# A change to a kernel

A Trainium2 kernel in raw Bass. Each change is traced through the code before it is run; then its result is given, and at the end why.

## The inputs

From the reference program:

~~~python
kernel_name = 'mk_adj_preln_d2_adj_r2_4a18cd'
_drawn_inputs = setup_inputs
def setup_inputs(seed: int=0):
    np.random.seed(seed)
    _w = jnp.asarray
    def _rec_inputs():
        import jax
        import jax.numpy as jnp
        _gk = jax.random.key(seed)
        x = -0.0005207 + 1.001 * jax.random.normal(jax.random.fold_in(_gk, 1), (2048, 256), jnp.float32)
        _w = (1.0 + jnp.arange(2048, dtype=jnp.float32)) ** (-0.5)
        _w = _w / _w.mean()
        _pij = jnp.clip(0.0078125 * _w[:, None] * _w[None, :], 0.0, 1.0)
        _a = jax.random.uniform(jax.random.fold_in(_gk, 2), (2048, 2048)) < _pij
        _af = _a.astype(jnp.float32)
        adj = _af
        return (x, adj)
    x, adj = _rec_inputs()
    def _L0_gnn_setup():
        import jax, jax.numpy as jnp
        import numpy as np
        N = 2048
        INPUT_DIM = 256
        KEY_DIM = 64
        OUT_DIM = 256
        N_HEADS = 8
        IDENTITY_BIAS = 0.01
        MASK_VAL = 1e+16
        def _xavier(key, shape, gain=np.sqrt(2.0)):
            std = gain * np.sqrt(2.0 / (shape[-2] + shape[-1]))
            return jax.random.normal(key, shape, dtype=jnp.float32) * np.float32(std)
        key = jax.random.key(seed)
        kx, ka, kk, kq, kv, ko = jax.random.split(key, 6)
        node_matrix = jax.random.normal(kx, (N, INPUT_DIM), dtype=jnp.float32)
        adjacency_matrix = jax.random.bernoulli(ka, 0.01, (N, N)).astype(jnp.float32)
        Wks = _xavier(kk, (N_HEADS, INPUT_DIM, KEY_DIM))
        Wqs = _xavier(kq, (N_HEADS, INPUT_DIM, KEY_DIM))
        Wvs = _xavier(kv, (N_HEADS, INPUT_DIM, KEY_DIM))
        Wo = _xavier(ko, (N_HEADS, KEY_DIM, OUT_DIM))
        return {'node_matrix': node_matrix, 'adjacency_matrix': adjacency_matrix, 'Wks': Wks, 'Wqs': Wqs, 'Wvs': Wvs, 'Wo': Wo}
    _L0_gnn_all = _L0_gnn_setup()
    _L0_gnn_in = {k: v for k, v in _L0_gnn_all.items() if k in ('Wks', 'Wqs', 'Wvs', 'Wo')}
    del _L0_gnn_all
    def _L1_gnn_setup():
        import jax, jax.numpy as jnp
        import numpy as np
        EPS = 1e-08
        key = jax.random.key(seed)
        k1, k2, k3, k4 = jax.random.split(key, 4)
        N, IN, OUT = (4096, 256, 256)
        x = jax.random.normal(k1, (N, IN), dtype=jnp.float32)
        adj = jax.random.uniform(k2, (N, N), dtype=jnp.float32)
        W = jax.random.normal(k3, (OUT, IN), dtype=jnp.float32) * (1.0 / np.sqrt(IN))
        b = jax.random.normal(k4, (OUT,), dtype=jnp.float32) * 0.01
        return {'x': x, 'adj': adj, 'W': W, 'b': b}
    _L1_gnn_all = _L1_gnn_setup()
    _L1_gnn_in = {k: v for k, v in _L1_gnn_all.items() if k in ('W', 'b')}
    del _L1_gnn_all
    return {'x': x, 'adj': adj, 'L0_gnn_Wks': _L0_gnn_in['Wks'], 'L0_gnn_Wqs': _L0_gnn_in['Wqs'], 'L0_gnn_Wvs': _L0_gnn_in['Wvs'], 'L0_gnn_Wo': _L0_gnn_in['Wo'], 'L1_gnn_W': _L1_gnn_in['W'], 'L1_gnn_b': _L1_gnn_in['b']}
def setup_inputs(seed=0):
    import zlib
    import numpy as np
    out = dict(_drawn_inputs(seed))
    spreads = {}
    factors = {'L1_gnn_b': 8.0}
    for name, (base, spread) in spreads.items():
        noise = np.random.default_rng([zlib.crc32(name.encode()), seed]).standard_normal(out[name].shape)
        drawn = base * np.exp(spread * noise) if base else spread * noise
        out[name] = jnp.asarray(drawn.astype(out[name].dtype))
    for name, factor in factors.items():
        out[name] = (out[name] * factor).astype(out[name].dtype)
    return out
~~~

## The kernel

This version passes the check below. Parts that the changes do not touch are left out, as marked.

~~~python
import concourse.bass as bass
from concourse import mybir
from contextlib import ExitStack
LAG = 3
LAG_BUFS = 4
LEAD = 3
PIECES = (1.3, 1.3, 0.65, 0.65)
AHEAD = (1.3, 7.8, 14.3, 20.8)
SPACING = 0.99
def place_jobs(jobs, steps):
    places, at = [], 0.0
    for _ in range(steps):
# ... lines 13 to 17 left out
    for n, job in enumerate(jobs):
# ... lines 19 to 34 left out
def adj_preln_kernel(nc, x, adj, Wks, Wqs, Wvs, Wo, W1, b1, out):
    fp32 = mybir.dt.float32
    fp16 = mybir.dt.float16
# ... lines 38 to 40 left out
    N, D = x.shape
    H, _, KD = Wqs.shape
    P = 128
    NT = N // P
    KT = D // P
    HK = H * KD
    CT = HK // P
    QB = 512
    NB = N // QB
    TB = QB // P
    MP = NT // 2
    ST = NB * MP
    HALF = 1024
    LN_EPS, DEG_EPS = 1e-5, 1e-8
    BIG = float(2 ** 53)
    MASK_STEP, DIAG_EPS = mask_constants()
    WS = 64.0
    VW = 2 * KD + 1
    JOBS = aux_jobs(NB, TB, N // HALF)
    NJ = len(JOBS) + 1
    POS = {job: i for i, job in enumerate(JOBS)}
    CROW_LAST = ("crow", NB // 2 - 1)
    PERIOD = JOBS[:LEAD] + [CROW_LAST] + JOBS[LEAD:]
    def job(h, kind, i):
        if (kind, i) == CROW_LAST:
            return (h + 1) * NJ + (LEAD - 1 if not (isinstance(h, int) and h == H - 1) else -1)
        n = POS[(kind, i)]
        if isinstance(h, int) and h == 0:
# ... lines 69 to 74 stand in the diff
        lo, hi = jobs[0], jobs[-1] + 1
        if JOBS[lo - 1][0] == "crow" and lo > 0:
            lo -= 1
        if JOBS[hi - 1:hi] and t == NT:
            hi = len(JOBS)
        mine = JOBS[lo:hi]
# ... lines 81 to 84 left out
    def lo_count(h, s):
        mine = sum(pool_step(k) for k in range(s + 1))
        total = sum(pool_step(k) for k in range(ST))
        return h * (ST - total) + (s + 1 - mine), h * total + mine
# ... lines 89 to 91 left out
    mask_dram = nc.dram_tensor("mask_rows", (NT, P, N), bf16, kind="Internal").ap()
    ctx = ExitStack()
    with ctx:
# ... lines 95 to 98 left out
        def sem(name):
            return ctx.enter_context(nc.semaphore(name))
        mask_T = sb("mask_T", [P, NT, N], bf16)
        mask_row = sb("mask_row", [P, 2, N], bf16)
        packs = sb("packs", [P, 2, 4, N], fp16)
        split_hi = sb("split_hi", [P, HALF], fp16)
        split_lo = sb("split_lo", [P, HALF], fp16)
        values = sb("values", [P, 2, NT, VW], fp16)
# ... lines 107 to 109 left out
        work = sb("work", [P, 6 * 1024], fp32)
        heads_out = sb("heads_out", [P, NT, HK], fp32)
        junk = sb("junk", [P, HALF], bf16)
        id32 = sb("id32", [P, P], fp32)
        id16 = sb("id16", [P, P], fp16)
        idb = sb("idb", [P, P], bf16)
# ... lines 116 to 122 left out
        stats = sb("stats", [P, NT, 6], fp32)
        mv = sb("mv", [P, NT, 2], fp32)
        ve = sb("ve", [P, NT], fp32)
        root = sb("root", [P, NT], fp32)
        rstd = sb("rstd", [P, NT], fp32)
        newton = sb("newton", [P, NT], fp32)
        shift = sb("shift", [P, NT], fp32)
        deg = sb("deg", [P, NT], fp32)
        deg_root = sb("deg_root", [P, NT], fp32)
        dis = sb("dis", [P, NT], fp32)
        adj_diag = sb("adj_diag", [P, NT], fp32)
# ... lines 134 to 144 left out
        heads_flat = heads_out[:, :, :].rearrange("p t c -> p (t c)")
        rows_in = heads_flat[:, 0:NA * N].rearrange("p (b m) -> p b m", b=NA)
        wv_in = heads_flat[:, NA * N:NA * N + KT * HK].rearrange("p (t c) -> p t c", t=KT)
        NM = 6
        mask_packs = packs[:, 1, :, :].bitcast(bf16)
        def mask_buf(t):
            return mask_packs[:, t % NM, :] if t % NM < 4 else mask_row[:, t % NM - 4, :]
# ... lines 152 to 155 left out
        wo = late[:, 0:CT * D].rearrange("p (c d) -> p c d", d=D)
        w1_in = late[:, CT * D:(CT + KT) * D].rearrange("p (t d) -> p t d", d=D)
        bias = late[:, (CT + KT) * D:(CT + KT + 1) * D]
        w1T = wv[:, :, :, :].rearrange("p a t c -> p (a t c)").bitcast(fp32)[:, 0:KT * D]\
            .rearrange("p (t d) -> p t d", d=D)
        x2 = packs[:, 0, :, :].rearrange("p a n -> p (a n)").bitcast(fp32)\
# ... lines 162 to 178 stand in the diff
        x_parts = [sem(f"x_parts{i}") for i in range(4)]
        rows_loaded = [sem(f"rows_loaded{i}") for i in range(NA)]
        mask_loaded = [sem(f"mask_loaded{i}") for i in range(2)]
        mask_stored = [sem(f"mask_stored{i}") for i in range(NM)]
        x_again = sem("x_again")
        out_stored = sem("out_stored")
# ... lines 185 to 191 stand in the diff
        norm_done = sem("norm_done")
        tr_done = sem("tr_done")
        tr_hi = sem("tr_hi")
        tr_used = sem("tr_used")
# ... lines 196 to 204 left out
        aux_done = sem("aux_done")
# ... lines 206 to 209 left out
        scores_ready = sem("scores_ready")
        exp_done = sem("exp_done")
        hi_done = sem("hi_done")
        lo_dve = sem("lo_dve")
# ... lines 214 to 220 stand in the diff
        x2_done = sem("x2_done")
        g_norm = sem("g_norm")
        g_hi = sem("g_hi")
        g_ready = sem("g_ready")
        adjT_ready = sem("adjT_ready")
        x2b_ready = sem("x2b_ready")
        agg_done = sem("agg_done")
        agg_ready = sem("agg_ready")
        y_done = sem("y_done")
        y_ready = sem("y_ready")
# ... lines 231 to 233 left out
        def _(sp):
            for i in range(4):
                part = slice(i * NT // 4, (i + 1) * NT // 4)
                sp.dma_start(x_in[:, part, :], x_rows[:, part, :]).then_inc(x_parts[i], 16)
# ... lines 238 to 256 left out
            sp.wait_ge(aux_done, 2 * job(0, "max", 2 * NT - 1) + 2)
            def mask_rows(h):
                for t in range(NT):
                    if t >= 2:
                        sp.wait_ge(aux_done, 2 * job(h, "max", 2 * t - 3) + 2)
                    elif not (isinstance(h, int) and h == 1):
                        sp.wait_ge(aux_done, 2 * job(h - 1, "max", 2 * (NT + t) - 3) + 2)
                    sp.dma_start(mask_row[:, t % 2, :], mask_dram[t]).then_inc(mask_loaded[t % 2], 16)
# ... lines 265 to 268 left out
            sp.wait_ge(scores_ready, (H - 1) * ST)
            sp.dma_start(x2, x_rows).then_inc(x_again, 16)
            sp.wait_ge(aux_done, 2 * job(H - 1, "max", 0) + 2)
            sp.dma_start(wo, Wo.rearrange("h k d -> (h k) d").rearrange("(c p) d -> p c d", p=P))\
                .then_inc(late_loaded, 16)
            sp.dma_start(w1_in, W1.rearrange("(t p) d -> p t d", p=P)).then_inc(late_loaded, 16)
            sp.dma_start(bias, b1.rearrange("(a d) -> a d", a=1).to_broadcast([P, D])).then_inc(late_loaded, 16)
            for t in range(NT):
                sp.wait_ge(y_ready, t + 1)
                sp.dma_start(out_rows[:, t, :], x2[:, t, :]).then_inc(out_stored, 16)
            sp.wait_ge(out_stored, 16 * NT)
        @block.gpsimd
        def _(pool):
            g = nc.gpsimd
            g.memset(id32[:, :], 0.0).then_inc(order_pool, 1)
            g.memset(diag_floor[:, :], -BIG).then_inc(order_pool, 1)
            pool.wait_ge(order_pool, 2)
            g.affine_select(out=id32[:, :], in_=id32[:, :], compare_op=ALU.not_equal, fill=1.0,
                            base=0, pattern=[[-1, P]], channel_multiplier=1).then_inc(consts, 1)
            g.affine_select(out=diag_floor[:, :], in_=diag_floor[:, :], compare_op=ALU.not_equal,
                            fill=DIAG_EPS, base=0, pattern=[[-1, P]], channel_multiplier=1).then_inc(consts, 1)
            pool.wait_ge(consts, 2)
# ... lines 291 to 298 stand in the diff
            masks_stored(pool)
            pool.wait_ge(maskT_filled, NT)
            pool.wait_ge(aux_done, 2 * job(0, "max", 2 * NT - 1) + 2)
            g.memset(packs[64:65, 1, 1, :], -1.0).then_inc(order_pool, 1)
            pool.wait_ge(order_pool, 3)
            low_parts(0)
# ... lines 305 to 311 stand in the diff
                rows = x2[:, b * TB:(b + 1) * TB, :]
                g.tensor_tensor(rows, rows, bias.rearrange("p (o d) -> p o d", o=1).to_broadcast([P, TB, D]),
                                ALU.add).then_inc(x2b_ready, 1)
        @block.scalar
        def _(act):
            a = nc.scalar
            for half in range(2):
                cols = slice(half * NT // 2, (half + 1) * NT // 2)
                act.wait_ge(var_ready, half + 1)
                a.activation(root[:, cols], ve[:, cols], ACT.Sqrt).then_inc(root_ready, 1)
            def raw_mask(t):
                act.wait_ge(rows_loaded[t % NA], 16 * (t // NA + 1))
                if t >= NM:
                    act.wait_ge(mask_stored[t % NM], 16 * (t // NM))
                    act.wait_ge(maskT_filled, t - NM + 1)
                    act.wait_ge(aux_done, 2 * job(0, "max", 2 * (t - NM) + 1) + 2)
                a.activation(mask_buf(t)[:, :], rows_in[:, t % NA, :], ACT.Copy, scale=BIG, bias=-BIG,
                             accum_out=deg[:, t:t + 1]).then_inc(mask_raw, 1)
            def keep_mask_T(t):
                act.wait_ge(maskT_filled, t + 1)
                a.activation(mask_T[:, 0:MP, t * P:(t + 1) * P],
                             sc_bf(t)[:, 0:HALF].rearrange("p (m q) -> p m q", q=P), ACT.Copy).then_inc(maskT_act, 1)
            for t in range(NT):
                if t % 8 == 0:
                    act.wait_ge(rstd_ready, t // 8 + 1)
                last = a.activation(h_in[:, t, :], x_in[:, t, :], ACT.Relu,
                                    bias=shift[:, t:t + 1], scale=rstd[:, t:t + 1])
                if t % 8 == 7:
                    last.then_inc(norm_done, 1)
            for g in range(2 * KT):
                half, t = g // KT, g % KT
                act.wait_ge(tr_done, g + 1)
                a.activation(hT[:, 0, t, half * HALF:(half + 1) * HALF], group_ps(g), ACT.Copy).then_inc(tr_hi, 1)
# ... lines 345 to 351 left out
            def probabilities(h, first):
                for s in range(ST):
                    n = h * ST + s
                    act.wait_ge(scores_ready, n + 1)
                    if not first or s >= 2:
                        ps = s - 2 if s >= 2 else s - 2 + ST
# ... lines 358 to 362 left out
                    a.activation(prob(s), sc_flat(s), ACT.Exp).then_inc(exp_done, 1)
                    if not first or s >= LAG_BUFS:
                        act.wait_ge(pv_done, n - LAG_BUFS + 1)
                    act.wait_ge(exp_done, n + 1)
                    a.activation(prob_hi(s), prob(s), ACT.Copy).then_inc(hi_done, 1)
            probabilities(0, True)
            with act.Fori(0, (H - 2) // 2) as i:
# ... lines 370 to 409 stand in the diff
            chain = {"base": 0, "n": 0}
            def link(ins):
                chain["n"] += 1
                return ins.then_inc(order_dve, 1)
            def settle():
                dve.wait_ge(order_dve, chain["base"] + chain["n"])
            def newton_rsqrt(y, r, value, w):
                link(v.reciprocal(y, r))
                settle()
                link(v.tensor_tensor(w, y, y, ALU.mult))
                settle()
                link(v.tensor_tensor(w, w, value, ALU.mult))
                settle()
                link(v.tensor_scalar(w, w, -0.5, 1.5, ALU.mult, ALU.add))
                settle()
                link(v.tensor_tensor(y, y, w, ALU.mult))
                settle()
# ... lines 427 to 429 left out
            for half in range(2):
                cols = slice(half * NT // 2, (half + 1) * NT // 2)
# ... lines 432 to 439 left out
                v.tensor_scalar(ve[:, cols], mv[:, cols, 1], LN_EPS, None, ALU.add).then_inc(var_ready, 1)
                dve.wait_ge(root_ready, half + 1)
                newton_rsqrt(rstd[:, cols], root[:, cols], ve[:, cols], newton[:, cols])
                v.scalar_tensor_tensor(out=shift[:, cols], in0=mv[:, cols, 0], scalar=-1.0, in1=rstd[:, cols],
                                       op0=ALU.mult, op1=ALU.mult).then_inc(rstd_ready, 1)
            dve.wait_ge(w_loaded, 16 * 3 * KT)
            for src, dst, q in ((wqk_in[:, :, :, 0:KD], wqk[:, :, :, :, 0:KD], True),
                                (wqk_in[:, :, :, KD:2 * KD], wqk[:, :, :, :, KD:2 * KD], False),
                                (wv_in, wv[:, :, :, :], False)):
                scale = WS * KD ** -0.5 if q else WS
# ... lines 450 to 455 left out
            dve.sem_inc(w_split, 1)
            for g in range(2 * KT):
                half, t = g // KT, g % KT
                cols = slice(half * HALF, (half + 1) * HALF)
                dve.wait_ge(tr_hi, g + 1)
                v.tensor_tensor(hT[:, 1, t, cols], group_ps(g), hT[:, 0, t, cols], ALU.subtract).then_inc(tr_used, 1)
            def drain(h, kind, i, par, in_loop, masks_here=False):
# ... lines 463 to 494 left out
                elif kind == "max":
# ... lines 496 to 499 left out
                    for c in range(2):
                        quarter = 2 * half + c
                        dve.wait_ge(aux_ready, 2 * n + 1 + c)
                        if in_loop:
                            dve.sem_inc(max_begun, 1)
                        v.tensor_tensor_reduce(out=junk[:, c * QB:(c + 1) * QB], in0=aux_ps[:, c, :],
                                               in1=rows[:, quarter * QB:(quarter + 1) * QB],
                                               scale=1.0, scalar=-3e38, op0=ALU.add, op1=ALU.max,
                                               accum_out=cmax[:, par, t, quarter:quarter + 1]).then_inc(aux_done, 1)
                    if i % (4 * TB) == 4 * TB - 1:
                        tiles = slice(i // (4 * TB) * 2 * TB, (i // (4 * TB) + 1) * 2 * TB)
                        dve.wait_ge(aux_done, 2 * n + 2)
                        v.tensor_reduce(out=c16[:, par, tiles], in_=cmax[:, par, tiles, :],
                                        axis=mybir.AxisListType.X, op=ALU.max).then_inc(c_ready, 1)
                else:
                    dve.wait_ge(aux_ready, 2 * n + 2)
                    v.tensor_copy(qB(par)[64:65, i * HALF:(i + 1) * HALF], aux_flat[0:1, :]).then_inc(aux_done, 2)
            dve.wait_ge(consts, NC)
            def finish_mask(t):
                blk = mask_buf(t)[:, t * P:(t + 1) * P]
# ... lines 520 to 526 left out
                v.tensor_tensor(blk, blk, diag_floor[:, :], ALU.max).then_inc(mask_built, 1)
# ... lines 528 to 547 left out
            def evacuate(h, b):
                settle()
                link(v.reciprocal(o_rec[:, :], acc[:, :, 2 * KD]))
                link(v.tensor_copy(o_lo[:, :, :], acc[:, :, 0:KD]))
                settle()
                v.tensor_tensor(o_sum[:, :, :], acc[:, :, KD:2 * KD], o_lo[:, :, :], ALU.add).then_inc(acc_used, 1)
                dve.wait_ge(acc_used, NB * h + b + 1)
# ... lines 555 to 560 stand in the diff
                if not first:
                    chain["base"], chain["n"] = LINKS * h + (links0 - 3), 0
                def low(hh, st):
                    if not pool_step(st):
                        dve.wait_ge(hi_done, hh * ST + st + 1)
                        v.tensor_tensor(prob_lo(st), prob(st), prob_hi(st), ALU.subtract).then_inc(lo_dve, 1)
                def drains(slot):
                    for kind, i in at_slot[slot]:
                        if (kind, i) == CROW_LAST:
                            drain(h, kind, i, par, True)
                        elif not last:
# ... lines 572 to 587 stand in the diff
                    want = LINKS - (3 if first else 0)
                    assert chain["n"] - (links0 if first else 0) == want, (chain["n"], want)
            period(0, 0, True, False)
            with dve.Fori(0, (H - 2) // 2) as i:
# ... lines 592 to 655 stand in the diff
            m = nc.tensor
            pe.wait_ge(consts, NC)
            for g in range(2 * KT):
# ... lines 659 to 661 left out
                for u in range(8):
                    last = m.transpose(group_ps(g)[:, u * P:(u + 1) * P], h_in[:, half * 8 + u, t * P:(t + 1) * P],
                                       id32[:, :])
                last.then_inc(tr_done, 1)
            pe.wait_ge(w_split, 1)
            pe.wait_ge(tr_used, 2 * KT)
            TERMS = ((0, 0), (1, 0), (0, 1))
            def fill(h, kind, i, par, in_loop):
                n = job(h, kind, i)
                if kind == "max" and i == 0:
                    pe.wait_ge(packs_ready, 2 * h + 2)
                if kind == "crow":
                    pe.wait_ge(c_ready, NB // 2 * h + i + 1)
                def bank(c):
                    if in_loop or n >= 1:
                        pe.wait_ge(aux_done, 2 * n - 1 + c)
                if kind == "proj":
                    for c in range(2):
                        bank(c)
                        if in_loop:
                            pe.sem_inc(proj_begun, 1)
                        cols = slice(i * HALF + c * QB, i * HALF + (c + 1) * QB)
                        steps = [(t, wp, hp) for t in range(KT) for wp, hp in TERMS]
                        for k, (t, wp, hp) in enumerate(steps):
                            weights = wqk[:, wp, t, :, :].rearrange("p h c -> p (h c)")
                            last = m.matmul(aux_ps[:, c, :], weights[:, bass.ds(h * 2 * KD, 2 * KD)],
                                            hT[:, hp, t, cols], start=(k == 0), stop=(k == len(steps) - 1))
                        last.then_inc(aux_ready, 1)
                elif kind == "value":
                    bank(1)
                    for u in range(NT):
                        steps = [(t, wp, hp) for t in range(KT) for wp, hp in TERMS]
                        for k, (t, wp, hp) in enumerate(steps):
                            last = m.matmul(aux_flat[:, u * KD:(u + 1) * KD], hT[:, hp, t, u * P:(u + 1) * P],
                                            wv[:, wp, t, bass.ds(h * KD, KD)],
                                            start=(k == 0), stop=(k == len(steps) - 1))
                    last.then_inc(aux_ready, 2)
# ... lines 699 to 705 left out
                else:
                    bank(1)
                    for u in range(2 * TB):
                        t = i * 2 * TB + u
                        last = m.matmul(aux_flat[0:1, u * P:(u + 1) * P], c16[:, par, t:t + 1],
                                        id16[:, :], start=True, stop=True)
                    last.then_inc(aux_ready, 2)
            def transpose_mask(t):
# ... lines 714 to 717 left out
                for u in range(NT):
                    last = m.transpose(sc_bf(t)[:, u * P:(u + 1) * P], mask_buf(t)[:, u * P:(u + 1) * P],
                                       idb[:, :])
                last.then_inc(maskT_filled, 1)
# ... lines 722 to 734 left out
            def scores(h, s, par, first, a):
                b, pair = s // MP, s % MP
                if s % (2 * MP) == 0 and a == 0:
                    pe.wait_ge(aux_done, 2 * job(h, "crow", b // 2) + 2)
                if a == 0 and (not first or s >= 2):
                    pe.wait_ge(exp_done, h * ST + s - 1)
# ... lines 741 to 746 left out
                last = m.matmul(dst, mask_id[:, :], mask_T[:, t, q], start=False, stop=True)
                if a == 1:
                    last.then_inc(scores_ready, 1)
            def weigh(h, s, par, first, a):
                b, pair = s // MP, s % MP
# ... lines 752 to 756 left out
                if pair == 0 and a == 0 and not (first and b == 0):
                    pe.wait_ge(acc_used, NB * h + b)
                t = 2 * pair + a
                for u in range(TB):
                    cols = slice(a * QB + u * P, a * QB + (u + 1) * P)
                    m.matmul(acc[:, u, 0:VW], prob_hi(s)[:, cols], values[:, par, t, :],
                             start=(t == 0 and u % 2 == 0), stop=False, skip_group_check=True)
                    last = m.matmul(acc[:, u, KD:VW], prob_lo(s)[:, cols], values[:, par, t, KD:VW],
# ... lines 765 to 770 stand in the diff
                        if (kind, i) == CROW_LAST:
                            fill(h, kind, i, par, True)
                        elif not last:
                            fill(h + 1, kind, i, 1 - par, True)
                for s in range(ST):
# ... lines 776 to 781 stand in the diff
                        elif not first:
                            weigh(h - 1, ST + s - LAG, 1 - par, False, a)
                        fills(4 * s + 2 + a)
            period(0, 0, True, False)
            with pe.Fori(0, (H - 2) // 2) as i:
# ... lines 787 to 795 stand in the diff
                for u in range(KT):
                    last = m.transpose(scores_ps[0][:, 1, t * D + u * P:t * D + (u + 1) * P],
# ... lines 798 to 848 stand in the diff
    for i in range(1024):
        step = 1 + i / 1024
        want = 0.01 / step
# ... lines 852 to 856 left out
        if best is None or miss < best[0]:
# ... lines 858 to 880 left out
~~~

## The check

Each version is built for the chip and then run in the instruction-level simulator with its race detector on. The run must end, and the outputs must be finite and agree with the reference within bounds. A version can fail by a data race, a semaphore race, a deadlock, NaN or inf, wrong values, a read of memory that it has not written, or a refusal by the build. The simulator fills memory that was never written with NaN and refuses most reads of bytes that still belong to an earlier tile.

## Change 1, to the kernel above

~~~diff
--- before.py
+++ after.py
@@ -69,6 +69,15 @@
             return n
         return h * NJ + n - (n < LEAD)
     at_slot = place_jobs(PERIOD, ST)
+    def out_step(t):
+        return MP + LAG + 1 + 2 * t
+    IN_LOOP = (ST - MP - LAG - 1) // 2
+    def out_tile(s):
+        t = (s - out_step(0)) // 2
+        return t if s >= out_step(0) and s % 2 == out_step(0) % 2 and t < NT else None
+    RESTORE = {8: [(0, 0), (0, 1)], 10: [(0, 2), (0, 3)], 20: [(1, 0)], 22: [(1, 1)], 24: [(1, 2)],
+               26: [(1, 3)], 28: [(2, 0)], 30: [(2, 1)]}
+    RESTORE_LATE = [(2, 2), (2, 3)] + [(3, k) for k in range(NT // TB)]
     def head0_jobs(t):
         first = 0 if t == 3 else 2 * (t - 1)
         jobs = [n for n, (kind, i) in enumerate(JOBS) if kind == "max" and first <= i < 2 * t]
@@ -162,17 +171,27 @@
             .rearrange("p (t d) -> p t d", d=D)
         g_split = hT[:, :, :, :].rearrange("p a b n -> p (a b n)")\
             .rearrange("p (t a d) -> p t a d", a=2, d=D)
-        def ot_sb(t): return work[:, 2048 + 512 * (t % 2):2560 + 512 * (t % 2)]
+        wo_parts = mask_row[:, 0, :].bitcast(fp16).rearrange("p (a c d) -> p a c d", a=2, d=D)
+        even_values = values[:, 0, :, :].rearrange("p t c -> p (t c)")
+        def o_parts(t): return even_values[:, 2 * HK * (t % 2):2 * HK * (t % 2 + 1)]
+        def ot_sb(t): return (split_hi if t % 2 == 0 else split_lo)[:, :]
         def g_f(g): return work[:, 1024 * (g % 2):1024 * (g % 2) + 1024]
-        def agg_sb(b): return work[:, 1024 * (b % 2):1024 * (b % 2) + 1024]
+        def agg_sb(b): return work[:, 1024 * b + 2048:1024 * b + 3072]
         scores_ps = [pb(f"scores_ps{i}", [P, 2, QB], fp32) for i in range(2)]
         aux_ps = pb("aux_ps", [P, 2, QB], fp32)
         acc_ps = pb("acc_ps", [P, 2, QB], fp32)
         acc = acc_ps[:, :, :].rearrange("p b (j c) -> p (b j) c", c=QB // 2)
         aux_flat = aux_ps[:, :, :].rearrange("p b c -> p (b c)")
+        acc_flat = acc_ps[:, :, :].rearrange("p b c -> p (b c)")
+        ot_ps = aux_ps[:, 0, :].bitcast(fp16)
+        def wo_ps(t): return aux_ps[:, 1, D * (t % 2):D * (t % 2 + 1)]
         def sc_flat(i): return scores_ps[i % 2][:, :, :].rearrange("p b c -> p (b c)")
         def group_ps(g):
-            return (sc_flat(0), sc_flat(1), aux_flat, acc_ps[:, :, :].rearrange("p b c -> p (b c)"))[g]
+            return (sc_flat(0), sc_flat(1), aux_flat, acc_flat)[g]
+        def agg_ps(b):
+            return (scores_ps[0], scores_ps[1], aux_ps, acc_ps)[b][:, :, :]
+        def y_ps(t):
+            return sc_flat(t // TB % 2)[:, t % TB * D:(t % TB + 1) * D]
         def sc_bf(i): return sc_flat(i).bitcast(bf16)
         w_loaded = sem("w_loaded")
         late_loaded = sem("late_loaded")
@@ -185,7 +204,6 @@
         consts = sem("consts")
         order_dve = sem("order_dve")
         order_pool = sem("order_pool")
-        order_act = sem("order_act")
         var_ready = sem("var_ready")
         root_ready = sem("root_ready")
         rstd_ready = sem("rstd_ready")
@@ -214,7 +232,9 @@
         lo_pool = sem("lo_pool")
         pv_done = sem("pv_done")
         acc_used = sem("acc_used")
-        heads_done = sem("heads_done")
+        wo_split = sem("wo_split")
+        o_hi_ready = sem("o_hi_ready")
+        o_lo_ready = sem("o_lo_ready")
         ot_filled = sem("ot_filled")
         ot_ready = sem("ot_ready")
         wo_done = sem("wo_done")
@@ -291,8 +311,13 @@
             g.tensor_copy(id16[:, :], id32[:, :]).then_inc(consts, 1)
             g.tensor_copy(idb[:, :], id32[:, :]).then_inc(consts, 1)
             g.tensor_scalar(mask_id[:, :], id32[:, :], MASK_STEP, None, ALU.mult).then_inc(consts, 1)
-            def low_parts(h):
+            def low_parts(h, last=False):
                 for s in range(ST):
+                    t = out_tile(s + 1)
+                    if last and t is not None:
+                        pool.wait_ge(o_hi_ready, t + 1)
+                        g.tensor_tensor(o_parts(t)[:, HK:2 * HK], heads_out[:, t, :], o_parts(t)[:, 0:HK],
+                                        ALU.subtract).then_inc(o_lo_ready, 1)
                     if pool_step(s):
                         pool.wait_ge(hi_done, h * ST + s + 1)
                         g.tensor_tensor(prob_lo(s), prob(s), prob_hi(s), ALU.subtract).then_inc(lo_pool, 1)
@@ -305,7 +330,7 @@
             with pool.Fori(0, (H - 2) // 2) as i:
                 low_parts(2 * i + 1)
                 low_parts(2 * i + 2)
-            low_parts(H - 1)
+            low_parts(H - 1, True)
             pool.wait_ge(late_loaded, 48)
             for b in range(NB):
                 pool.wait_ge(g_norm, b + 1)
@@ -370,40 +395,47 @@
                 probabilities(2 * i + 1, False)
                 probabilities(2 * i + 2, False)
             probabilities(H - 1, False)
+            def keep_heads_T(t):
+                act.wait_ge(ot_filled, t + 1)
+                act.wait_ge(wo_done, t - 1)
+                a.activation(ot_sb(t), ot_ps, ACT.Copy).then_inc(ot_ready, 1)
+            def block_roots(n, first, end):
+                cols = slice(first * TB, end * TB)
+                act.wait_ge(var_ready, 4 + n)
+                a.activation(root[:, cols], ve[:, cols], ACT.Sqrt).then_inc(root_ready, 1)
+            def normalise(n, b):
+                act.wait_ge(rstd_ready, 3 + n)
+                if b >= 2:
+                    act.wait_ge(g_ready, b - 1)
+                for u in range(TB):
+                    k = b * TB + u
+                    last = a.activation(g_f(b)[:, u * D:(u + 1) * D], x2[:, k, :], ACT.Relu,
+                                        bias=shift[:, k:k + 1], scale=rstd[:, k:k + 1])
+                last.then_inc(g_norm, 1)
+                act.wait_ge(g_norm, b + 1)
+                a.activation(g_split[:, b * TB:(b + 1) * TB, 0, :],
+                             g_f(b).rearrange("p (t d) -> p t d", d=D), ACT.Copy).then_inc(g_hi, 1)
             act.wait_ge(var_ready, 3)
-            a.activation(deg_root[:, :], dis[:, :], ACT.Sqrt).then_inc(root_ready, 1)
-            act.wait_ge(pv_done, H * ST)
+            a.activation(deg_root[:, :], deg[:, :], ACT.Sqrt).then_inc(root_ready, 1)
+            block_roots(0, 0, 2)
+            keep_heads_T(IN_LOOP)
+            keep_heads_T(IN_LOOP + 1)
             act.wait_ge(w1_tr, 1)
             a.activation(w1T.rearrange("p a b -> p (a b)"), scores_ps[0][:, 1, :], ACT.Copy).then_inc(w1_used, 1)
-            for t in range(NT):
-                act.wait_ge(ot_filled, t + 1)
-                if t >= 2:
-                    act.wait_ge(wo_done, t - 1)
-                a.activation(ot_sb(t), scores_ps[t % 2][:, 0, :], ACT.Copy).then_inc(ot_ready, 1)
-                if t % TB == TB - 1:
-                    b = t // TB
-                    act.wait_ge(var_ready, 4 + b)
-                    a.activation(root[:, b * TB:t + 1], ve[:, b * TB:t + 1], ACT.Sqrt).then_inc(root_ready, 1)
-                if t % TB == 2 and t > TB or t == NT - 1:
-                    for b in ([t // TB - 1] if t < NT - 1 else [NB - 1]):
-                        act.wait_ge(rstd_ready, 3 + b)
-                        if b >= 2:
-                            act.wait_ge(g_ready, b - 1)
-                        for u in range(TB):
-                            k = b * TB + u
-                            last = a.activation(g_f(b)[:, u * D:(u + 1) * D], x2[:, k, :], ACT.Relu,
-                                                bias=shift[:, k:k + 1], scale=rstd[:, k:k + 1])
-                        last.then_inc(g_norm, 1)
-                        act.wait_ge(g_norm, b + 1)
-                        a.activation(g_split[:, b * TB:(b + 1) * TB, 0, :],
-                                     g_f(b).rearrange("p (t d) -> p t d", d=D), ACT.Copy).then_inc(g_hi, 1)
+            act.wait_ge(pv_done, H * ST)
+            normalise(0, 0)
+            keep_heads_T(NT - 4)
+            normalise(0, 1)
+            block_roots(1, 2, 3)
+            keep_heads_T(NT - 3)
+            keep_heads_T(NT - 2)
+            normalise(1, 2)
+            keep_heads_T(NT - 1)
+            block_roots(2, 3, 4)
+            normalise(2, 3)
             for b in range(NB):
                 act.wait_ge(agg_done, b + 1)
-                if b < 2:
-                    act.wait_ge(g_ready, NB)
-                else:
-                    act.wait_ge(y_done, TB * (b - 1))
-                a.activation(agg_sb(b), sc_flat(b), ACT.Copy).then_inc(agg_ready, 1)
+                a.activation(agg_sb(b), agg_ps(b).rearrange("p b c -> p (b c)"), ACT.Copy).then_inc(agg_ready, 1)
         @block.vector
         def _(dve):
             v = nc.vector
@@ -555,6 +587,73 @@
                 link(v.tensor_tensor(heads_out[:, b * TB:(b + 1) * TB, bass.ds(h * KD, KD)], o_sum[:, :, :],
                                      o_rec[:, :].rearrange("p (t o) -> p t o", o=1).to_broadcast([P, TB, KD]),
                                      ALU.mult))
+            def split_heads(t, both):
+                settle()
+                if t >= 2:
+                    dve.wait_ge(ot_filled, t - 1)
+                v.tensor_copy(o_parts(t)[:, 0:HK], heads_out[:, t, :]).then_inc(o_hi_ready, 1)
+                if both:
+                    dve.wait_ge(o_hi_ready, t + 1)
+                    v.tensor_tensor(o_parts(t)[:, HK:2 * HK], heads_out[:, t, :], o_parts(t)[:, 0:HK],
+                                    ALU.subtract).then_inc(o_lo_ready, 1)
+            def keep_heads_T(t):
+                dve.wait_ge(ot_filled, t + 1)
+                if t >= 2:
+                    dve.wait_ge(wo_done, t - 1)
+                v.tensor_copy(ot_sb(t), ot_ps).then_inc(ot_ready, 1)
+            def residual(t):
+                dve.wait_ge(wo_done, t + 1)
+                v.scalar_tensor_tensor(out=x2[:, t, :], in0=wo_ps(t), scalar=1.0 / WS, in1=x2[:, t, :],
+                                       op0=ALU.mult, op1=ALU.add).then_inc(x2_done, 1)
+                dve.wait_ge(x2_done, t + 1)
+                link(v.bn_stats(stats[:, t, :], x2[:, t, :]))
+                settle()
+                link(v.bn_aggr(mv[:, t, :], stats[:, t, :]))
+            def variances(first, end):
+                cols = slice(first * TB, end * TB)
+                settle()
+                v.tensor_scalar(ve[:, cols], mv[:, cols, 1], LN_EPS, None, ALU.add).then_inc(var_ready, 1)
+            def scales(n, first, end):
+                cols = slice(first * TB, end * TB)
+                dve.wait_ge(root_ready, 4 + n)
+                newton_rsqrt(rstd[:, cols], root[:, cols], ve[:, cols], newton[:, cols])
+                link(v.scalar_tensor_tensor(out=rstd[:, cols], in0=rstd[:, cols], scalar=0.25, in1=dis[:, cols],
+                                            op0=ALU.mult, op1=ALU.mult))
+                settle()
+                v.scalar_tensor_tensor(out=shift[:, cols], in0=mv[:, cols, 0], scalar=-1.0, in1=rstd[:, cols],
+                                       op0=ALU.mult, op1=ALU.mult).then_inc(rstd_ready, 1)
+            def low_g(b):
+                dve.wait_ge(g_hi, b + 1)
+                v.tensor_tensor(g_split[:, b * TB:(b + 1) * TB, 1, :], g_f(b).rearrange("p (t d) -> p t d", d=D),
+                                g_split[:, b * TB:(b + 1) * TB, 0, :], ALU.subtract).then_inc(g_ready, 1)
+            def restore(b, k):
+                if k == 0:
+                    dve.wait_ge(scores_ready, (H - 1) * ST + (b + 1) * MP)
+                part = mask_T[:, k * TB:(k + 1) * TB, b * QB:(b + 1) * QB]
+                link(v.tensor_scalar(part, part, 1.0 / BIG, 1.0, ALU.mult, ALU.add))
+                if k == NT // TB - 1:
+                    settle()
+                    for t in range(b * TB, (b + 1) * TB):
+                        blk = mask_T[:, t, t * P:(t + 1) * P]
+                        v.scalar_tensor_tensor(out=blk, in0=idb[:, :], scalar=adj_diag[:, t:t + 1], in1=blk,
+                                               op0=ALU.mult, op1=ALU.add).then_inc(adjT_ready, 1)
+            def last_head(s):
+                if s == 6:
+                    link(v.tensor_scalar(adj_diag[:, :], adj_diag[:, :], 1.0 / BIG, None, ALU.mult))
+                    link(v.tensor_scalar(deg[:, :], deg[:, :], 1.0 / BIG, float(N), ALU.mult, ALU.add))
+                    settle()
+                    v.tensor_scalar(deg[:, :], deg[:, :], DEG_EPS, None, ALU.add).then_inc(var_ready, 1)
+                if s == 7:
+                    dve.wait_ge(late_loaded, 48)
+                    dve.wait_ge(aux_done, 2 * job(H - 1, "max", 2 * NT - 1) + 2)
+                    hi, lo = (wo_parts[:, a, :, :].rearrange("p c d -> p (c d)") for a in range(2))
+                    flat = wo.rearrange("p c d -> p (c d)")
+                    link(v.tensor_scalar(hi, flat, WS, None, ALU.mult))
+                    settle()
+                    v.scalar_tensor_tensor(out=lo, in0=flat, scalar=WS, in1=hi, op0=ALU.mult,
+                                           op1=ALU.subtract).then_inc(wo_split, 1)
+                for b, k in RESTORE.get(s, ()):
+                    restore(b, k)
             LINKS = 3 * NB + 5
             links0 = chain["n"]
             def period(h, par, first, last):
@@ -572,16 +671,28 @@
                             drain(h + 1, kind, i, 1 - par, True)
                 for s in range(ST):
                     drains(4 * s)
+                    if last:
+                        last_head(s)
                     if s >= 1:
                         low(h, s - 1)
+                    if last and out_tile(s + 1) is not None:
+                        split_heads(out_tile(s + 1), False)
                     drains(4 * s + 1)
                     drains(4 * s + 2)
+                    if last and out_tile(s) is not None:
+                        keep_heads_T(out_tile(s))
                     if (s - LAG) % MP == MP - 1 and s >= LAG:
                         dve.wait_ge(pv_done, h * ST + s - LAG + 1)
                         evacuate(h, (s - LAG) // MP)
                     if s == LAG - 1 and not first:
                         dve.wait_ge(pv_done, h * ST)
                         evacuate(h - 1, NB - 1)
+                    if last and out_tile(s - 1) is not None:
+                        if s == out_step(0) + 1:
+                            dve.wait_ge(x_again, 16)
+                        residual(out_tile(s - 1))
+                        if out_tile(s - 1) == 2 * TB - 1:
+                            variances(0, 2)
                     drains(4 * s + 3)
                 low(h, ST - 1)
                 if not last:
@@ -592,64 +703,38 @@
                 period(2 * i + 1, 1, False, False)
                 period(2 * i + 2, 0, False, False)
             period(H - 1, 1, False, True)
+            split_heads(IN_LOOP + 1, True)
+            dve.wait_ge(root_ready, 3)
+            newton_rsqrt(dis[:, :], deg_root[:, :], deg[:, :], newton[:, :])
+            scales(0, 0, 2)
+            residual(IN_LOOP)
             dve.wait_ge(pv_done, H * ST)
             evacuate(H - 1, NB - 1)
-            settle()
-            dve.sem_inc(heads_done, 1)
-            link(v.tensor_scalar(adj_diag[:, :], adj_diag[:, :], 1.0 / BIG, None, ALU.mult))
-            link(v.tensor_scalar(deg[:, :], deg[:, :], 1.0 / BIG, float(N), ALU.mult, ALU.add))
-            settle()
-            link(v.tensor_scalar(dis[:, :], deg[:, :], DEG_EPS, None, ALU.add))
-            settle()
-            dve.sem_inc(var_ready, 1)
-            for t in range(NT):
-                link(v.tensor_scalar(mask_T[:, t, :], mask_T[:, t, :], 1.0 / BIG, 1.0, ALU.mult, ALU.add))
-            settle()
-            for t in range(NT):
-                blk = mask_T[:, t, t * P:(t + 1) * P]
-                v.scalar_tensor_tensor(out=blk, in0=idb[:, :], scalar=adj_diag[:, t:t + 1], in1=blk,
-                                       op0=ALU.mult, op1=ALU.add).then_inc(adjT_ready, 1)
-            dve.wait_ge(root_ready, 3)
-            link(v.tensor_copy(ve[:, :], dis[:, :]))
-            settle()
-            newton_rsqrt(dis[:, :], deg_root[:, :], ve[:, :], newton[:, :])
-            dve.wait_ge(x_again, 16)
-            for t in range(NT):
-                dve.wait_ge(wo_done, t + 1)
-                link(v.tensor_tensor(x2[:, t, :], x2[:, t, :], aux_ps[:, t % 2, 0:D], ALU.add))
-                settle()
-                dve.sem_inc(x2_done, 1)
-                link(v.bn_stats(stats[:, t, :], x2[:, t, :]))
-                settle()
-                link(v.bn_aggr(mv[:, t, :], stats[:, t, :]))
-                if t % TB == TB - 1:
-                    b = t // TB
-                    cols = slice(b * TB, t + 1)
-                    settle()
-                    link(v.tensor_scalar(ve[:, cols], mv[:, cols, 1], LN_EPS, None, ALU.add))
-                    settle()
-                    dve.sem_inc(var_ready, 1)
-                    dve.wait_ge(root_ready, 4 + b)
-                    newton_rsqrt(rstd[:, cols], root[:, cols], ve[:, cols], newton[:, cols])
-                    link(v.scalar_tensor_tensor(out=rstd[:, cols], in0=rstd[:, cols], scalar=0.25, in1=dis[:, cols],
-                                                op0=ALU.mult, op1=ALU.mult))
-                    settle()
-                    link(v.scalar_tensor_tensor(out=shift[:, cols], in0=mv[:, cols, 0], scalar=-1.0,
-                                                in1=rstd[:, cols], op0=ALU.mult, op1=ALU.mult))
-                    settle()
-                    dve.sem_inc(rstd_ready, 1)
-                if t % TB == TB - 1 and t >= 2 * TB - 1 or t == NT - 1:
-                    for b in ([t // TB - 1] + ([NB - 1] if t == NT - 1 else [])):
-                        dve.wait_ge(g_hi, b + 1)
-                        v.tensor_tensor(g_split[:, b * TB:(b + 1) * TB, 1, :],
-                                        g_f(b).rearrange("p (t d) -> p t d", d=D),
-                                        g_split[:, b * TB:(b + 1) * TB, 0, :], ALU.subtract).then_inc(g_ready, 1)
+            split_heads(NT - 4, True)
+            split_heads(NT - 3, True)
+            residual(IN_LOOP + 1)
+            variances(2, 3)
+            low_g(0)
+            split_heads(NT - 2, True)
+            scales(1, 2, 3)
+            low_g(1)
+            residual(NT - 4)
+            split_heads(NT - 1, True)
+            residual(NT - 3)
+            residual(NT - 2)
+            low_g(2)
+            residual(NT - 1)
+            variances(3, 4)
+            scales(2, 3, 4)
+            low_g(3)
+            for b, k in RESTORE_LATE:
+                restore(b, k)
             link(v.tensor_scalar(dis[:, :], dis[:, :], 4.0, None, ALU.mult))
             settle()
             dve.wait_ge(x2b_ready, NB)
             for t in range(NT):
                 dve.wait_ge(y_done, t + 1)
-                v.scalar_tensor_tensor(out=x2[:, t, :], in0=acc_ps[:, t % 2, 0:D], scalar=dis[:, t:t + 1],
+                v.scalar_tensor_tensor(out=x2[:, t, :], in0=y_ps(t), scalar=dis[:, t:t + 1],
                                        in1=x2[:, t, :], op0=ALU.mult, op1=ALU.add).then_inc(y_ready, 1)
         @block.tensor
         def _(pe):
@@ -765,6 +850,26 @@
                                     start=False, stop=(t == NT - 1), skip_group_check=True)
                 if a == 1:
                     last.then_inc(pv_done, 1)
+            def transpose_heads(t):
+                pe.wait_ge(o_lo_ready, t + 1)
+                if t == 0:
+                    pe.wait_ge(aux_done, 2 * job(H - 1, *CROW_LAST) + 2)
+                else:
+                    pe.wait_ge(ot_ready, t)
+                for u in range(2 * CT):
+                    last = m.transpose(ot_ps[:, u * P:(u + 1) * P], o_parts(t)[:, u * P:(u + 1) * P], id16[:, :])
+                last.then_inc(ot_filled, 1)
+            def project_out(t):
+                pe.wait_ge(ot_ready, t + 1)
+                if t == 0:
+                    pe.wait_ge(wo_split, 1)
+                if t >= 2:
+                    pe.wait_ge(x2_done, t - 1)
+                steps = [(c, wp, op) for c in range(CT) for wp, op in TERMS]
+                for k, (c, wp, op) in enumerate(steps):
+                    last = m.matmul(wo_ps(t), ot_sb(t)[:, op * HK + c * P:op * HK + (c + 1) * P],
+                                    wo_parts[:, wp, c, :], start=(k == 0), stop=(k == len(steps) - 1))
+                last.then_inc(wo_done, 1)
             def period(h, par, first, last):
                 def fills(slot):
                     for kind, i in at_slot[slot]:
@@ -776,6 +881,10 @@
                     for a in range(2):
                         scores(h, s, par, first, a)
                         fills(4 * s + a)
+                        if last and a == 0 and out_tile(s) is not None:
+                            transpose_heads(out_tile(s))
+                        if last and a == 1 and out_tile(s - 1) is not None:
+                            project_out(out_tile(s - 1))
                     for a in range(2):
                         if s >= LAG:
                             weigh(h, s - LAG, par, first, a)
@@ -787,9 +896,13 @@
                 period(2 * i + 1, 1, False, False)
                 period(2 * i + 2, 0, False, False)
             period(H - 1, 1, False, True)
-            for s in range(ST - LAG, ST):
+            for n, s in enumerate(range(ST - LAG, ST)):
+                if n < 2:
+                    transpose_heads(IN_LOOP + n)
                 for a in range(2):
                     weigh(H - 1, s, 1, False, a)
+                if n < 2:
+                    project_out(IN_LOOP + n)
             pe.wait_ge(late_loaded, 48)
             pe.wait_ge(exp_done, H * ST)
             for t in range(KT):
@@ -798,51 +911,45 @@
                                        w1_in[:, u, t * P:(t + 1) * P], id32[:, :])
             last.then_inc(w1_tr, 1)
             pe.wait_ge(w1_used, 1)
-            pe.wait_ge(heads_done, 1)
-            for t in range(NT + 1):
-                if t < NT:
-                    if t >= 2:
-                        pe.wait_ge(ot_ready, t - 1)
-                    for c in range(CT):
-                        last = m.transpose(scores_ps[t % 2][:, 0, c * P:(c + 1) * P],
-                                           heads_out[:, t, c * P:(c + 1) * P], id32[:, :])
-                    last.then_inc(ot_filled, 1)
-                if t >= 1:
-                    k = t - 1
-                    pe.wait_ge(ot_ready, k + 1)
-                    if k >= 2:
-                        pe.wait_ge(x2_done, k - 1)
-                    for c in range(CT):
-                        last = m.matmul(aux_ps[:, k % 2, 0:D], ot_sb(k)[:, c * P:(c + 1) * P], wo[:, c, :],
-                                        start=(c == 0), stop=(c == CT - 1))
-                    last.then_inc(wo_done, 1)
-            pe.wait_ge(adjT_ready, NT)
-            pe.wait_ge(g_ready, NB)
-            def aggregate(b):
-                if b >= 2:
-                    pe.wait_ge(agg_ready, b - 1)
+            def aggregate(b, t):
                 for c in range(KT):
-                    for t in range(NT):
-                        for part in range(2):
-                            last = m.matmul(scores_ps[b % 2][:, c, :], g_split[:, t, part, c * P:(c + 1) * P],
-                                            mask_T[:, t, b * QB:(b + 1) * QB],
-                                            start=(t == 0 and part == 0), stop=(t == NT - 1 and part == 1))
-                last.then_inc(agg_done, 1)
+                    for part in range(2):
+                        last = m.matmul(agg_ps(b)[:, c, :], g_split[:, t, part, c * P:(c + 1) * P],
+                                        mask_T[:, t, b * QB:(b + 1) * QB],
+                                        start=(t == 0 and part == 0), stop=(t == NT - 1 and part == 1))
+                if t == NT - 1:
+                    last.then_inc(agg_done, 1)
+            def first_blocks(t):
+                if t % TB == 0:
+                    pe.wait_ge(g_ready, t // TB + 1)
+                for b in range(2):
+                    aggregate(b, t)
             def transform(b):
                 pe.wait_ge(agg_ready, b + 1)
+                if b >= 2:
+                    pe.wait_ge(y_ready, TB * (b - 1))
                 for u in range(TB):
-                    t = b * TB + u
-                    if t >= 2:
-                        pe.wait_ge(y_ready, t - 1)
                     for c in range(KT):
-                        last = m.matmul(acc_ps[:, t % 2, 0:D],
+                        last = m.matmul(y_ps(b * TB + u),
                                         agg_sb(b)[:, c * QB + u * P:c * QB + (u + 1) * P],
                                         w1T[:, c, :], start=(c == 0), stop=(c == KT - 1))
                     last.then_inc(y_done, 1)
-            aggregate(0)
-            for b in range(1, NB):
-                aggregate(b)
-                transform(b - 1)
+            pe.wait_ge(adjT_ready, 2 * TB)
+            for n in range(4):
+                transpose_heads(NT - 4 + n)
+                first_blocks(2 * n)
+                first_blocks(2 * n + 1)
+                project_out(NT - 4 + n)
+            for t in range(8, NT):
+                first_blocks(t)
+            for b in range(2, NB):
+                pe.wait_ge(adjT_ready, (b + 1) * TB)
+                if b == 2:
+                    pe.wait_ge(x2_done, NT)
+                for t in range(NT):
+                    aggregate(b, t)
+                transform(b - 2)
+            transform(NB - 2)
             transform(NB - 1)
 def mask_constants():
     best = None
~~~

### Trace

1. Hunks in order.
 - Helpers: `out_step(t) = 12 + 2t`, `IN_LOOP = (32-8-3-1)//2 = 10`, `out_tile`, `RESTORE`.
 - Buffers: `wo_parts` in `mask_row`, `o_parts` in `values[:, 0]`, `ot_sb` in `split_hi`/`split_lo`, `agg_sb` in `work[2048:6144]`. PSUM: `ot_ps` is aux bank 0, `wo_ps` both halves of aux bank 1, `y_ps` two tiles per scores bank, `agg_ps` all eight banks.
 - Semaphores: `order_act`, `heads_done` out; `wo_split`, `o_hi_ready`, `o_lo_ready` in.
 - Pool: low parts of output tiles in the last head.
 - ACT: `keep_heads_T`, `block_roots`, `normalise`, and an `agg_sb` copy without its `g_ready` and `y_done` waits.
 - DVE: split, keep, residual, restore and statistics helpers, called in the last period and in a new tail.
 - PE: `transpose_heads`, `project_out`, per-tile `aggregate`, `transform` on `y_ps`.

2. Are the head blocks finished before being split? `split_heads(out_tile(s + 1), False)` runs tile t at s = 11+2t. Evacuations of head 7 come at s = 10, 18, 26 and after the loop. Tile 0 at s=11, tile 4 at s=19 and tile 8 at s=27 each follow their block, and `settle()` covers the last link. At s=31 `out_tile(32)` is 10, so tile 10 is split there. Tile 11 follows the loop and tiles 12 to 15 follow `evacuate(H - 1, NB - 1)`. Closed.

3. Does `o_parts` overwrite values still in use? `o_parts` spans 2048 fp16 of 16*129 = 2064. Head 6 reads `values[:, 0]` until its last `weigh` at s=2 of the last period, and DVE waits `pv_done, h * ST` there, before s=11. Reuse of a half waits `dve.wait_ge(ot_filled, t - 1)`, and Pool's low write waits `o_hi_ready, t + 1`, which follows that wait. Closed.

4. Who increments `o_lo_ready`? Pool does for `out_tile(s + 1)` with s = 11, 13, ..., 31, so tiles 0 to 10: eleven increments. DVE does from `split_heads(IN_LOOP + 1, True)`, tile 11, onward. PE's `pe.wait_ge(o_lo_ready, t + 1)` for tile 10 asks for 11. Can DVE's first increment be the eleventh, with Pool's tile 10 still open?
 - DVE for tile 11 waits `ot_filled >= 10`. That gives transposes 0 to 9, hence Pool tiles 0 to 9 only.
 - It then waits `o_hi_ready >= 12`, which DVE itself raises.
 - Before that at s=31 it passes `residual(9)`, waiting `wo_done >= 10`. PE reaches that after `weigh` of step 27, so it needs no Pool work of iteration 31.
 - `low(h, 31)` at most waits `hi_done`, an ACT increment. ACT's printed waits there are `scores_ready` for step 31, `pv_done` for step 27 and its own `exp_done`. Lines 358 to 362 are left out; the index `ps` formed beside them is s-2 = 29, before Pool's iteration 31.
 Nothing printed orders Pool's tile-10 subtract before DVE's tile-11 increment. With Pool late, the count becomes 10 + 1 = 11 through DVE, and `transpose_heads(10)` reads `o_parts(10)[:, HK:]` before Pool has written it. The wait at 11 can be met by either engine's increment.

5. Is `ot_ready`, also raised by two engines, the same? DVE raises tiles 0 to 9, ACT from 10. ACT waits `ot_filled, 11`, and `transpose_heads(10)` waited `ot_ready, 10`, so all DVE increments are in first. Closed; the contrast makes step 4 specific to `o_lo_ready`.

6. PSUM bank 1 of aux: `project_out(t)` writes one half while `residual(t-1)` reads the other. PE waits only `x2_done, t - 1`, which covers residual t-2. For t up to 9, `ot_ready` t+1 comes from DVE's `keep_heads_T(t)`, issued after residual(t-1) and its own `x2_done` wait, so those are ordered. For t=10, ACT supplies `ot_ready`, and the chain behind it reaches DVE only at `split_heads(10)`, before `residual(9)`. So DVE's read and PE's write are unordered in one bank. The Trainium skill's PSUM page says two engines on one bank and quadrant collide even at disjoint columns. t=11 against `residual(10)` is the same.

7. `transform(b)`: y tiles u=0 and u=1 share a scores bank. PE raises `y_done` after u=0 and writes u=1 at once, while DVE reads `y_ps(0)` on `y_done, 1`. The old code used separate banks of `acc_ps`. This is a second bank conflict, later in the run.

8. Accumulation groups: first-block aggregates interleave b and c but use four separate banks, each started at t=0, part 0. `agg_ps(2)` waits `x2_done, NT`, and acc was evacuated before that. A half-bank start in `wo_ps` clears only bits of finished groups. Closed.

9. The fp16 transposes write 8*128 = 1024 fp16 = 2048 bytes, exactly bank 0, with unit step and even counts. `transpose_heads(t)` waits `ot_ready, t`, so the prior copy is out. `ot_sb(t)` reuse waits `wo_done, t - 1`. Closed.

10. Restores: block 0 at s=8 waits `scores_ready` 224+8, block 1 at s=20 waits for 16 steps, block 2 at s=28 waits for 24. PE is already at or past those. `wo_parts` waits for the last max of head 7, drained in the previous period, so `mask_row` is free. Closed.

11. Deadlock in the tail? ACT `keep_heads_T(11)`, then w1, then `normalise(0, 0)` on `rstd_ready` 3, from `scales(0, 0, 2)`, which needs `root_ready` 4 after `var_ready` 4 at s=27. PE's `first_blocks(0)` needs `g_ready` 1, issued by DVE after residual(11); that needs `project_out(11)`, ahead of it on PE. `residual(12)` needs `project_out(12)`, behind `g_ready` 1 only. `first_blocks(4)` needs `g_ready` 2, before residual(12) on DVE. `normalise(1, 2)` needs `rstd_ready` 4, before low_g(1). No cycle.

12. Counts: `var_ready` goes 3, 4, 5, 6; `root_ready` 3, 4, 5, 6; `rstd_ready` 3, 4, 5. They match `4 + n` and `3 + n`.

13. Ranking: the ambiguous wait at `o_lo_ready` 11 stands ahead of `project_out(10)` in PE's own order, so it likely shows before the aux bank conflict; the y conflict comes last. None has a closing line in the printed code. The forecast is a semaphore race, with the PSUM bank conflict as the nearest alternative.

Verdict before the run: it fails with a semaphore race (chance of passing: 23 in 100).

### Result

The version failed with a semaphore race.

~~~text
SemaphoreRace: DVE (I-4355) increments semaphore 152:o_lo_ready from 11 to 12 and is not ordered after PE (I-10055)'s wait for it >= 11, which can be met by Pool (I-730) (incremented it to 11) and also by this update: on hardware the wait may pass after either.
~~~

## Trying a fix

Step 4 found this: PE's `o_lo_ready` wait for 11 counts Pool's tile 10, but DVE's tile-11 increment (11 to 12 here) may come before it passes. The repair orders DVE's increment behind Pool's eleven; `ot_ready`, the other shared count, is already ordered, as step 5 says.

~~~diff
--- before.py
+++ after.py
@@ -594,4 +594,5 @@
                 v.tensor_copy(o_parts(t)[:, 0:HK], heads_out[:, t, :]).then_inc(o_hi_ready, 1)
                 if both:
+                    dve.wait_ge(o_lo_ready, t)
                     dve.wait_ge(o_hi_ready, t + 1)
                     v.tensor_tensor(o_parts(t)[:, HK:2 * HK], heads_out[:, t, :], o_parts(t)[:, 0:HK],
~~~

For tile 11 the new wait asks for 11, which only Pool's tiles 0 to 10 can supply; later tiles ask for counts DVE has already brought up. Pool's tile 10 needs `o_hi_ready` 11, raised before DVE reaches the wait, so no cycle appears. The remaining risk is the shared PSUM banks of `wo_ps` and `y_ps` from steps 6 and 7, which this patch leaves alone and the first message may have hidden. Chance of passing: 66 in 100.

The patched version failed with a data race.

~~~text
PsumBankConflict: PSUM bank conflict (core 0): PE WRITE(aux_ps) and the earlier DVE READ(aux_ps) both use PSUM bank 5, partitions 0-31, and nothing orders them: the earlier instruction is DVE instruction #1686 and engine PE is only synchronized with DVE instructions through #1685. Two engines may not access one 2048-byte PSUM bank within the same 32-partition quadrant at the same time, reads included and whether or not their bytes overlap (here partitions 0-127 on DVE and 0-127 on PE): the bank is one single-ported RAM per partition and the hardware does not arbitrate. On trn2 the NEFF runs to completion and NRT reports TRAINIUM_NC_ERROR_TYPE_PSUM_COLLISION (NRT_EXEC_COMPLETED_WITH_ERR, code 1004), a colliding read can return corrupted data and a colliding Activation or DVE write is mostly dropped; measured for every pairing of a PE write, an Activation read or write and a DVE read or write in one block, clean across quadrants and across banks. Order the two with a semaphore wait, or put them on different banks. (neuron-cc's scheduler fences such pairs, in a pass concourse does not r
~~~

### A second try, on top of the first

The first fault is gone, and one that it hid now shows. The message names no tile, and its end is cut. PE writes `aux_ps` bank 1 of the pair (bank 5) while the earlier DVE read #1686 is unordered; PE is synchronized only through #1685. Step 6 traced this: both halves of `wo_ps` lie in that bank, and change 1 kept a wait, `x2_done` at t - 1, that fitted two banks. `residual(t - 1)` raises `x2_done` to t, so `project_out(t)` must wait for t; up to tile 9 `keep_heads_T` on DVE supplied that order, from tile 10 ACT does not. Step 7's slip is alike: `y_done` after tile u = 0 lets DVE read the bank PE fills with u = 1. Raising it by 2 after each odd tile publishes only a finished bank.

~~~diff
--- before.py
+++ after.py
@@ -865,6 +865,6 @@
                 if t == 0:
                     pe.wait_ge(wo_split, 1)
-                if t >= 2:
-                    pe.wait_ge(x2_done, t - 1)
+                if t >= 1:
+                    pe.wait_ge(x2_done, t)
                 steps = [(c, wp, op) for c in range(CT) for wp, op in TERMS]
                 for k, (c, wp, op) in enumerate(steps):
@@ -935,5 +935,6 @@
                                         agg_sb(b)[:, c * QB + u * P:c * QB + (u + 1) * P],
                                         w1T[:, c, :], start=(c == 0), stop=(c == KT - 1))
-                    last.then_inc(y_done, 1)
+                    if u % 2 == 1:
+                        last.then_inc(y_done, 2)
             pe.wait_ge(adjT_ready, 2 * TB)
             for n in range(4):
~~~

`residual(t - 1)` needs only `wo_done` t and stands on DVE before anything that needs `project_out(t)`, in the loop and in the tail, so the stricter wait adds no cycle. `y_done` still ends at 16, and each DVE wait for t + 1 is met once its pair is written; `transform(2)` and `transform(3)` already wait `y_ready` 4 and 8. The remaining risk is a further fault in left-out lines, such as the overlap of `work` with the probability buffers. Chance of passing: 80 in 100.

The patched version passed the check.

The passing run confirms the three edits together; the patched version was not run on a chip. The waits cure both reported faults: one puts DVE's increment behind Pool's eleven, the other PE's write behind DVE's read, where the program had left the order open. The `y_done` hunk rests on the code, as no run showed that conflict or tested the hunk alone. It gives up DVE starting on a pair's first tile while PE still fills the second, an overlap the shared bank forbids. The risk named for `work` was a guess at left-out lines.

## Why change 1 failed

The deciding rule for a counting wait: an increment that the wait did not count is safe when it is ordered after the wait, or after the increments that the wait counted. DVE's first low-part increment was ordered after neither. Before the change there was no such handover, since PE transposed `heads_out` directly after `heads_done`, which DVE alone raised.

The second fault has its own rule, given in the Trainium skill's page on PSUM: two engines must be kept apart by bank and quadrant, not by address. Before the change consecutive tiles used different banks, `aux_ps[:, t % 2, 0:D]` and `acc_ps[:, t % 2, 0:D]`, so a wait two tiles back was enough.

A chip could be harmed by the first fault too: `transpose_heads(10)` could read the low half of `o_parts(10)` while it still holds tile 8's data. The code settles that this order is open; how often it would occur was not measured.

The trace in hindsight. Step 4 decided the first result, and step 6 the second: once the shared count was ordered, the conflict in the `aux` bank showed. Step 13 had put them in that order and kept the bank conflict as the nearest alternative.

Step 4 leaned on left-out lines 358 to 362 through the printed index; the message confirms that the order is missing. Step 5 cleared `ot_ready` by the code, and the patched version passed with that semaphore unchanged.

Step 7's conflict was never reported, since both failing runs stopped at another fault. The patched version closes it, so the runs neither confirm nor contradict that step.

To carry over. When production of one buffer passes from one engine to another under a shared counting semaphore, check at the handover that the new engine's first increment is ordered after the old engine's last one or after the wait for it. When tiles move from separate PSUM banks into one, recount every wait that kept the engines apart.
